# A change to a kernel

A Trainium2 kernel in raw Bass. Each change is traced through the code before it is run; then its result is given, and at the end why.

## The inputs

The reference program's inputs, by name, type and shape:

~~~text
x: float32 [1250, 1024]
src: int32 [21250]
dst: int32 [21250]
edge_weight: float32 [21250]
L0_gnn_bias: float32 [1024]
L1_gnn_rms_w: float32 [1024]
L1_gnn_W_down: float32 [1024, 256]
L1_gnn_Wl: float32 [256, 256]
L1_gnn_Wr: float32 [256, 256]
L1_gnn_att: float32 [4, 64]
L1_gnn_W_up: float32 [256, 1024]
L2_gnn_W: float32 [1024, 1024]
L2_gnn_b: float32 [1024]
L3_gnn_W_self0: float32 [1024, 1024]
L3_gnn_W_neigh0: float32 [1024, 1024]
L3_gnn_b0: float32 [1024]
L3_gnn_W_self1: float32 [1024, 1024]
L3_gnn_W_neigh1: float32 [1024, 1024]
L3_gnn_b1: float32 [1024]
~~~

## The kernel

This version passes the check below. Parts that the changes do not touch are left out, as marked.

~~~python
from contextlib import ExitStack
import concourse.bass as bass
from concourse import mybir
DT = mybir.dt
F32, F32R, I32 = DT.float32, DT.float32r, DT.int32
ALU = mybir.AluOpType
ACT = mybir.ActivationFunctionType
AX = mybir.AxisListType
P = 128
NODES, EDGES = 1250, 21250
FEAT, HID, HEADS = 1024, 256, 4
HEAD_DIM = HID // HEADS
BLOCKS = -(-NODES // P)
ROWS = BLOCKS * P
KB = FEAT // P
HALF = 512
PART = P // 2
QUAD = HALF // P
PAIR = 2 * P
SUB = 55
SUBS = -(-NODES // SUB)
SUB_TILES = 8
WINDOW = SUB_TILES * P
GROUP = 32
ROW_GROUPS = 6
FINE = 8
ROW_FINES = GROUP // FINE * ROW_GROUPS
ROW_EDGES = GROUP * ROW_GROUPS
ROUNDS = -(-P * ROW_EDGES // WINDOW)
EDGES_HELD = (ROUNDS + 1) * WINDOW + P * ROW_EDGES
CELL = 11
CELL_VIEW = 2 * P
CELL_COLS = CELL * BLOCKS
BATCH = 4
BATCHES = -(-NODES // (CELL * BATCH))
CELLS = BATCH * BATCHES
# ... lines 37 to 42 stand in the diff
FAR_EDGE = 32768.0
NO_NODE = 4 * ROWS
EPS = 1e-5
RMS_EPS = 1e-6
SLOPE = 0.2
BOUND = 40.0
BIG_ROOT = 2.0 ** 50
class Memory:
    def __init__(self, nc, ctx, stage):
        self.nc, self.ctx, self.stage, self.named, self.gathered = nc, ctx, stage, [], []
    def sb(self, name, shape, dtype=F32, side=None):
        return self.ctx.enter_context(self.nc.sbuf_tensor(f"{self.stage}_{name}", shape, dtype, side=side))
    def ps(self, name, shape):
        return self.ctx.enter_context(self.nc.psum_tensor(f"{self.stage}_{name}", shape, F32))
    def sem(self, name):
        self.named.append(self.ctx.enter_context(self.nc.semaphore(f"{self.stage}_{name}")))
        return self.named[-1]
    def sems(self, name, n=2):
        return [self.sem(f"{name}{i}") for i in range(n)]
    def block(self, gpsimd_works=False):
        self.ctx.callback(self.clear)
        return self.ctx.enter_context(self.nc.Block(no_gpsimd_drain=not gpsimd_works))
    def clear(self):
        numbers = sorted(sem.num for sem in self.named)
        ends = [n for n in numbers if n + 1 not in numbers]
        if self.gathered:
            low = min(sem.num for sem in self.gathered)
            self.nc.gpsimd.dma_reset(range(low, low + len(self.gathered)))
        for first, last in zip([n for n in numbers if n - 1 not in numbers], ends):
            self.nc.gpsimd.sem_clear(range(first, last + 1))
        self.nc.all_engine_barrier(sem_only=True)
def find_ranges(nc, dve, nodes, hit, spans, starts, count, groups):
    wide = [P, count, groups]
    nc.vector.tensor_tensor(hit[:, 0], nodes[:, 1, :].unsqueeze(2).to_broadcast(wide),
                            spans[:, 0, :].unsqueeze(1).to_broadcast(wide), ALU.is_ge)
    nc.vector.tensor_tensor(hit[:, 1], nodes[:, 0, :].unsqueeze(2).to_broadcast(wide),
                            spans[:, 1, :].unsqueeze(1).to_broadcast(wide), ALU.is_le)
    dve.drain()
    nc.vector.tensor_tensor(hit[:, 0], hit[:, 0], hit[:, 1], ALU.mult)
    dve.drain()
    nc.vector.tensor_tensor(hit[:, 1], hit[:, 0], starts[:, 1, :].unsqueeze(1).to_broadcast(wide), ALU.mult)
    nc.vector.tensor_tensor(hit[:, 0], hit[:, 0], starts[:, 0, :].unsqueeze(1).to_broadcast(wide), ALU.mult)
    dve.drain()
def setup(nc, io, g, edge_fields):
    with ExitStack() as ctx:
        m = Memory(nc, ctx, "setup")
        iota_i = m.sb("iota_i", [P, ROWS], I32)
        row_i = m.sb("row_i", [P, 1], I32)
        cell_i = m.sb("cell_i", [P, CELLS], I32)
        start_i = m.sb("start_i", [P, ROW_GROUPS], I32)
        row = g["row"]
        dst_held = m.sb("dst_held", [P, ROW_GROUPS, GROUP], I32)
        spans = m.sb("spans", [P, 2, ROW_GROUPS])
        starts = m.sb("starts", [P, 2, ROW_GROUPS])
        cell_nodes = m.sb("cell_nodes", [P, 2, CELLS])
        cell_hit = m.sb("cell_hit", [P, 2, CELLS, ROW_GROUPS])
        found = [m.sb(f"found{n}", [P, P]) for n in range(2)]
        most = [m.sb(f"most{n}", [P, 1]) for n in range(2)]
        cell_first = m.sb("cell_first", [P, 1])
        cell_span = m.sb("cell_span", [P, 1])
        rounds = m.sb("rounds", [1, 1])
        found_t = [m.ps(f"found_t{n}", [P, P]) for n in range(2)]
        most_t = m.ps("most_t", [1, P])
        ranges_loaded, made, ident_step, ident_made, iota_made = (
            m.sem(n) for n in "ranges_loaded made ident_step ident_made iota_made".split())
        found_ready, found_turned, most_ready, most_turned = (
            m.sem(n) for n in "found_ready found_turned most_ready most_turned".split())
        one_ready, row_made = m.sem("one_ready"), m.sem("row_made")
        block = m.block(gpsimd_works=True)
        @block.sync
        def _(sp):
            sp.dma_start(dst_held[:, :, :].rearrange("p g n -> p (g n)"), io["dst_by_row"])\
                .then_inc(ranges_loaded, 16)
        @block.gpsimd
        def _(pool):
            pool.iota(cell_i[:, :], pattern=[[CELL, CELLS]], base=0, channel_multiplier=0).then_inc(made, 1)
            pool.iota(start_i[:, :], pattern=[[GROUP, ROW_GROUPS]], base=0, channel_multiplier=ROW_EDGES)\
                .then_inc(made, 1)
            pool.iota(row_i[:, :], pattern=[[0, 1]], base=0, channel_multiplier=1).then_inc(made, 1)
# ... lines 122 to 126 left out
            for b in range(CLEARED_BY_POOL):
                pool.iota(g["weights_held"][0:CELL_COLS, b, :].bitcast(I32), pattern=[[0, BATCH * P]], base=0,
                          channel_multiplier=0)
            pool.wait_ge(row_made, 1)
            gather_fields(nc, g, edge_fields, g["fields_landed"])
        @block.scalar
        def _(act):
            act.wait_ge(one_ready, 1)
            for part in range(2):
                nc.scalar.activation(g["counts_t"][:, part * BLOCKS // 2:(part + 1) * BLOCKS // 2, :],
                                     g["one"][:, :].unsqueeze(2).to_broadcast([P, BLOCKS // 2, ROWS]), ACT.Copy,
                                     scale=0.0)
            nc.scalar.activation(g["weights_held"][0:CELL_COLS, CLEARED_BY_POOL:, :],
                                 g["one"][0:CELL_COLS, :].unsqueeze(2)
                                 .to_broadcast([CELL_COLS, WEIGHT_BATCHES - CLEARED_BY_POOL, BATCH * P]), ACT.Copy,
                                 scale=0.0)
        @block.vector
        def _(dve):
            nc.vector.memset(g["one"][:, :], 1.0).then_inc(one_ready, 1)
            nc.vector.memset(g["eps"][:, :], EPS)
            nc.vector.memset(g["rms_eps"][:, :], RMS_EPS)
            for n in range(2):
                nc.vector.memset(found[n][:, :], 0.0)
            dve.wait_ge(made, 3)
            nc.vector.tensor_copy(cell_nodes[:, 0, :], cell_i[:, :])
            nc.vector.tensor_copy(starts[:, 0, :], start_i[:, :])
            nc.vector.tensor_copy(row[:, :], row_i[:, :])
            dve.drain()
            nc.vector.tensor_scalar(cell_nodes[:, 1, :], cell_nodes[:, 0, :], float(CELL - 1), None, ALU.add)
            nc.vector.tensor_scalar(starts[:, 1, :], starts[:, 0, :], float(GROUP), None, ALU.add)
            nc.vector.tensor_scalar(g["cell_base"][:, :], row[:, :], float(CELL), None, ALU.mult)
            dve.drain()
            nc.vector.tensor_scalar(starts[:, 0, :], starts[:, 0, :], -1.0, FAR_EDGE, ALU.mult, ALU.add)
            dve.wait_ge(ranges_loaded, 16)
            nc.vector.tensor_reduce(spans[:, 0, :], dst_held[:, :, :], AX.X, ALU.min)
            nc.vector.tensor_reduce(spans[:, 1, :], dst_held[:, :, :], AX.X, ALU.max)
            dve.drain()
            find_ranges(nc, dve, cell_nodes, cell_hit, spans, starts, CELLS, ROW_GROUPS)
            for n in range(2):
                nc.vector.tensor_reduce(found[n][:, 0:CELLS], cell_hit[:, n], AX.X, ALU.max).then_inc(found_ready, 1)
            dve.wait_ge(iota_made, 1)
            nc.vector.tensor_copy(g["iota"][:, :], iota_i[:, :])
            dve.wait_ge(found_turned, 2)
            for n in range(2):
                nc.vector.tensor_reduce(most[n][:, :], found_t[n][:, :], AX.X, ALU.max)
            dve.drain()
            nc.vector.tensor_scalar(cell_first[:, :], most[0][:, :], -1.0, FAR_EDGE, ALU.mult, ALU.add)
            dve.drain()
            nc.vector.tensor_scalar(cell_first[:, :], cell_first[:, :], float(P * ROW_EDGES - GROUP), None, ALU.min)
            dve.drain()
            nc.vector.tensor_scalar(g["cell_row"][:, :], cell_first[:, :], 1.0 / GROUP, None, ALU.mult)\
                .then_inc(row_made, 1)
            nc.vector.tensor_tensor(cell_span[:, :], most[1][:, :], cell_first[:, :], ALU.subtract)\
                .then_inc(most_ready, 1)
            nc.vector.tensor_scalar(g["pick"][:, :, :],
                                    g["iota"][:, 0:QUADS * HEADS].unsqueeze(2).to_broadcast([P, QUADS * HEADS, PART]),
                                    row[:, :], None, ALU.is_equal)
            dve.wait_ge(most_turned, 1)
            nc.vector.tensor_reduce(rounds[:, :], most_t[:, :], AX.X, ALU.max)
            dve.drain()
            nc.vector.tensor_scalar(rounds[:, :], rounds[:, :], 1.0 / CELL_VIEW, 0.5 - 0.5 / CELL_VIEW, ALU.mult, ALU.add)
            dve.drain()
            nc.vector.tensor_scalar(rounds[:, :], rounds[:, :], 1.0, None, ALU.max)
            dve.drain()
            nc.vector.tensor_copy(g["rounds"][:, 0:1], rounds[:, :])
        @block.tensor
        def _(pe):
            pe.wait_ge(ident_made, 1)
            for n in range(2):
                pe.wait_ge(found_ready, n + 1)
                nc.tensor.transpose(found_t[n][:, :], found[n][:, :], g["ident"][:, :]).then_inc(found_turned, 1)
            pe.wait_ge(most_ready, 1)
            nc.tensor.matmul(most_t[:, :], cell_span[:, :], g["ident"][:, :], start=True, stop=True)\
                .then_inc(most_turned, 1)
def gather_fields(nc, g, edge_fields, landed):
    nc.gpsimd.indirect_dma_start(g["fields"][:, :, :].rearrange("g e f -> g (e f)"), None,
                                 edge_fields.rearrange("(r n) f -> r (n f)", n=GROUP),
                                 bass.IndirectOffsetOnAxis(g["cell_row"][0:CELLS, :], 0)).then_inc(landed, 16)
def load_table(nc, g, function):
# ... lines 206 to 214 stand in the diff
        m = Memory(nc, ctx, "build")
        fields = g["fields"]
        key, part, weight = (fields[:, :, n].bitcast(F32) for n in range(FIELDS))
        src_high = m.sb("src_high", [CELLS, CELL_VIEW], I32)
        edge_key = m.sb("edge_key", [P, CELLS, 2])
        edge_src = m.sb("edge_src", [P, CELLS, 2])
        edge_weight = m.sb("edge_weight", [P, CELLS, 2])
        key_hot = [m.sb(f"key_hot{s}", [P, 2 * BATCH, CELL_COLS], F32R) for s in range(2)]
        src_hot = [m.sb(f"src_hot{s}", [P, 2 * BATCH, P], F32R) for s in range(2)]
        src_weight = [m.sb(f"src_weight{s}", [P, 2 * BATCH, P]) for s in range(2)]
        ones = m.sb("ones", [P, P], F32R)
        unread = m.sb("unread", [P, 2, P])
        count_ps = [m.ps(f"count_ps{s}", [P, BATCH * CELL_COLS]) for s in range(2)]
        weight_ps = [m.ps(f"weight_ps{s}", [CELL_COLS, BATCH * P]) for s in range(2)]
        turn_ps = [m.ps(f"turn_ps{s}", [P, HALF]) for s in range(2)]
        degree_ps = m.ps("degree_ps", [P, 2, PAIR])
        next_landed, row_moved = m.sem("next_landed"), m.sem("row_moved")
        m.gathered = [next_landed]
        key_made, part_made, fields_turned, weight_turned, weight_kept = (
            m.sem(n) for n in "key_made part_made fields_turned weight_turned weight_kept".split())
        src_ready, key_ready, weighted_ready, counted, cells_done, added, weight_out = (
            m.sem(n) for n in "src_ready key_ready weighted_ready counted cells_done added weight_out".split())
        degrees_summed, degrees_taken, rooted, weight_stored, counts_stored = (
            m.sem(n) for n in "degrees_summed degrees_taken rooted weight_stored counts_stored".split())
        raw_ready = m.sems("raw_ready", KB)
        first_ready = m.sem("first_ready")
        block = m.block(gpsimd_works=True)
        @block.gpsimd
        def _(pool):
            nc.gpsimd.tensor_scalar(g["cell_row"][:, :], g["cell_row"][:, :], CELL_VIEW // GROUP, None, ALU.add)\
                .then_inc(row_moved, 1)
            pool.wait_ge(row_moved, 1)
            pool.wait_ge(fields_turned, 4)
            pool.wait_ge(weight_turned, 2)
            gather_fields(nc, g, edge_fields, next_landed)
            pool.wait_ge(next_landed, 16)
        @block.sync
        def _(sp):
            def load_weights(k):
# ... lines 254 to 274 stand in the diff
            sp.wait_ge(counts_stored, 16 * BLOCKS)
        @block.vector
        def _(dve):
            nc.vector.memset(ones[:, :].bitcast(F32), 1.0)
            dve.wait_ge(g["fields_landed"], 16)
            nc.vector.tensor_scalar(src_high[:, :], fields[:, :, 1], 7, None, ALU.logical_shift_right)
            nc.vector.tensor_scalar(key, fields[:, :, 0], g["cell_base"][0:CELLS, :], float(BLOCKS),
                                    ALU.subtract, ALU.mult)
            dve.drain()
            nc.vector.tensor_scalar(fields[:, :, 1], fields[:, :, 1], P - 1, None, ALU.bitwise_and)
            nc.vector.tensor_tensor(key, key, src_high[:, :], ALU.add).then_inc(key_made, 1)
            dve.drain()
            nc.vector.tensor_copy(part, fields[:, :, 1]).then_inc(part_made, 1)
            dve.wait_ge(fields_turned, 4)
            for n, held in enumerate((edge_key, edge_src)):
                nc.vector.tensor_copy(held[:, :, :].rearrange("p g t -> p t g"),
# ... lines 291 to 321 stand in the diff
                for j in range(2):
                    nc.vector.tensor_tensor_reduce(unread[:, j, :], degree_ps[:, pair % 2, j * P:(j + 1) * P],
                                                   g["ident"][:, :], 1.0, 0.0, ALU.mult, ALU.add,
                                                   g["degree"][:, 2 * pair + j:2 * pair + j + 1])\
                        .then_inc(degrees_taken, 1)
            mark_sources(0)
            for b in range(BATCHES):
# ... lines 329 to 335 stand in the diff
                for pair in range(BLOCKS // 2):
                    if pair_at[pair] + COUNT_LAG + 2 == b:
                        take_degrees(pair)
            for b in range(BATCHES - COUNT_LAG, BATCHES):
                add_counts(b)
            for pair in range(BLOCKS // 2):
                if pair_at[pair] + COUNT_LAG + 2 >= BATCHES:
                    take_degrees(pair)
            dve.drain()
            dve.sem_inc(rooted, 1)
            nc.vector.tensor_scalar(g["inverse"][:, :], g["degree"][:, :], 1.0, None, ALU.max)
            dve.drain()
            nc.vector.reciprocal(g["inverse"][:, :], g["inverse"][:, :])
            dve.wait_ge(rooted, 2)
            nc.vector.reciprocal(g["root"][:, :], g["root"][:, :])
        @block.scalar
        def _(act):
            load_table(nc, g, ACT.Copy)
            act.wait_ge(weight_turned, 2)
            nc.scalar.activation(edge_weight[:, :, :].rearrange("p g t -> p t g"),
# ... lines 356 to 366 stand in the diff
                last.then_inc(weighted_ready, 1)
# ... lines 368 to 378 stand in the diff
                .then_inc(rooted, 1)
        @block.tensor
        def _(pe):
            for n, (held, made) in enumerate(((key, key_made), (part, part_made))):
                pe.wait_ge(made, 1)
                for t in range(2):
                    nc.tensor.transpose(turn_ps[0][:, (2 * n + t) * CELLS:(2 * n + t + 1) * CELLS],
                                        held[:, t * P:(t + 1) * P], g["ident"][0:CELLS, 0:CELLS])\
                        .then_inc(fields_turned, 1)
            pe.wait_ge(g["fields_landed"], 16)
# ... lines 389 to 400 stand in the diff
                                                src_hot[s][:, 2 * c + t, :], key_hot[s][:, 2 * c + t, :],
# ... lines 402 to 410 stand in the diff
                                                    key_hot[s][:, 2 * c + t, :].bitcast(F32),
# ... lines 412 to 418 stand in the diff
                if pair >= 2:
                    pe.wait_ge(degrees_taken, 2 * (pair - 1))
                for a in range(BLOCKS):
                    last = nc.tensor.matmul(degree_ps[:, pair % 2, :], ones[:, :],
                                            g["counts_t"][:, a, pair * PAIR:(pair + 1) * PAIR],
                                            start=(a == 0), stop=(a == BLOCKS - 1))
                last.then_inc(degrees_summed, 1)
            pe.wait_ge(weight_kept, 1)
            for b in range(BATCHES + 1):
                if b < BATCHES:
                    add_cells(b)
                for pair in range(BLOCKS // 2):
                    if pair_at[pair] + COUNT_LAG + 1 == b:
                        add_degrees(pair)
            for pair in range(BLOCKS // 2):
                if pair_at[pair] + COUNT_LAG + 1 > BATCHES:
                    add_degrees(pair)
def gather_half(nc, got, src, a, xl_d, landed):
    for t in range(QUAD):
        nc.gpsimd.indirect_dma_start(got[:, t, :], None, xl_d,
                                     bass.IndirectOffsetOnAxis(src[:, a * QUAD + t:a * QUAD + t + 1], 0))\
            .then_inc(landed, 16)
def picked(g, first, end):
    return g["pick"][:, first:end, :].rearrange("p x n -> p (x n)")
def rows(dram, tile):
    return dram[bass.ds(tile * P, P), :]
class WeightSplit:
    def __init__(self, m, name, dram, width, blocks=KB, scale=None):
        self.dram, self.width, self.blocks, self.scale = dram, width, blocks, scale
        self.slots = blocks
        self.hi = m.sb(f"{name}_hi", [P, blocks, width], F32R)
        self.lo = m.sb(f"{name}_lo", [P, blocks, width], F32R)
        self.raw = m.sb(f"{name}_raw", [P, self.slots, width])
        self.raw_ready = m.sems(f"{name}_raw_ready", self.slots)
        self.raw_free = m.sem(f"{name}_raw_free")
        self.hi_ready = m.sem(f"{name}_hi_ready")
    def load(self, sp):
        for k in range(self.blocks):
            if k >= self.slots:
                sp.wait_ge(self.raw_free, k - self.slots + 1)
            sp.dma_start(self.raw[:, k % self.slots, :], self.dram[k * P:(k + 1) * P, :])\
                .then_inc(self.raw_ready[k % self.slots], 16)
    def high(self, act, nc, blocks=None):
        for k in blocks or range(self.blocks):
            act.wait_ge(self.raw_ready[k % self.slots], 16 * (k // self.slots + 1))
            scale = 1.0 if self.scale is None else self.scale[:, k:k + 1]
            nc.scalar.activation(self.hi[:, k, :], self.raw[:, k % self.slots, :], ACT.Copy, scale=scale)\
                .then_inc(self.hi_ready, 1)
    def low(self, dve, nc):
        for k in range(self.blocks):
            dve.wait_ge(self.hi_ready, k + 1)
            scale = 1.0 if self.scale is None else self.scale[:, k:k + 1]
            nc.vector.scalar_tensor_tensor(out=self.lo[:, k, :], in0=self.raw[:, k % self.slots, :], scalar=scale,
                                           in1=self.hi[:, k, :].bitcast(F32), op0=ALU.mult,
                                           op1=ALU.subtract).then_inc(self.raw_free, 1)
    def wait(self, pe, k):
        pe.wait_ge(self.raw_free, k + 1)
def product(nc, out, hi, lo, split, width=FEAT):
    step = min(width, HALF)
    for k in range(split.blocks):
        split.wait(nc.tensor, k)
        for t, (x, w) in enumerate(((hi, split.hi), (hi, split.lo), (lo, split.hi))):
            for a in range(0, width, step):
                last = nc.tensor.matmul(out[:, a:a + step], x[:, k, :], w[:, k, a:a + step],
                                        start=(k == 0 and t == 0),
                                        stop=(k == split.blocks - 1 and t == 2))
    return last
class Norm:
    def __init__(self, m):
        self.stats = m.sb("ln_stats", [P, 2, 6])
        self.mean_var = m.sb("ln_mean_var", [P, 2])
        self.rstd = m.sb("ln_rstd", [P, 1])
        self.var_ready, self.std_ready = m.sem("ln_var_ready"), m.sem("ln_std_ready")
    def root(self, act, nc, g, n):
        act.wait_ge(self.var_ready, n)
        nc.scalar.activation(self.rstd[:, :], self.mean_var[:, 1:2], ACT.Sqrt, bias=g["eps"][:, :])\
            .then_inc(self.std_ready, 1)
    def program(self, dve, nc, out, x, n):
        for h in range(2):
            nc.vector.bn_stats(self.stats[:, h, :], x[:, h * HALF:(h + 1) * HALF])
        dve.drain()
        nc.vector.bn_aggr(self.mean_var[:, :], self.stats[:, :, :]).then_inc(self.var_ready, 1)
        dve.wait_ge(self.std_ready, n)
        nc.vector.reciprocal(self.rstd[:, :], self.rstd[:, :])
# ... lines 503 to 505 left out
def front_stage(nc, g, io, w_hi, w_lo, xt_first, x1_d, xl_d, xr_d, loop_d, best, summed, first_src, first_got,
# ... lines 507 to 509 left out
    with ExitStack() as ctx:
# ... lines 511 to 570 left out
        def own_scores(engine, first, end, nodes=PART):
# ... lines 572 to 671 left out
        def _(pe):
            def multiply(tile, half):
                u = tile % 2
                passes = [(part, k) for part in range(3) for k in range(KB)]
                for n in range(half * len(passes) // 2, (half + 1) * len(passes) // 2):
# ... lines 677 to 684 left out
                    held, weight = ((xt_hi, w_hi), (xt_lo, w_hi), (xt_hi, w_lo))[part]
                    for a in range(0, FEAT, HALF):
                        last = nc.tensor.matmul(y_ps[:, a:a + HALF], held[u][:, k, :], weight[:, k, a:a + HALF],
# ... lines 688 to 698 left out
            def multiply_turned(tile):
                pe.wait_ge(s["yt_lo_ready"], tile + 1)
                pe.wait_ge(s["down_ready"], tile)
                product(nc, down_ps, yt_hi, yt_lo, w, width=HID).then_inc(s["down_whole"], 1)
# ... lines 703 to 709 left out
            def multiply_down(tile):
# ... lines 711 to 716 left out
                product(nc, xl_ps, dt_hi, dt_lo, left, width=HID)
                product(nc, xr_ps, dt_hi, dt_lo, right, width=HID).then_inc(s["xl_whole"], 1)
# ... lines 719 to 808 left out
        def _(dve):
# ... lines 810 to 816 left out
            def add_bias(tile):
                u = tile % 2
                dve.wait_ge(x_ready[u], 16 * (tile // 2 + 1))
                nc.vector.tensor_tensor(x[:, u, :], x[:, u, :], bias[:, :], ALU.add).then_inc(s["bias_added"], 1)
            def finish(tile):
# ... lines 822 to 828 left out
                nc.vector.tensor_tensor(y[:, u, :], y_ps[:, :], x[:, u, :], ALU.add).then_inc(s["y_ps_free"], 1)
# ... lines 830 to 851 left out
            def take_heads(tile):
# ... lines 853 to 857 left out
                nc.vector.tensor_tensor(loop_sum[:, :], xr_ps[:, :], xl[:, u, :], ALU.add)\
# ... lines 859 to 865 left out
                nc.vector.tensor_reduce(loop_score[:, u, :].rearrange("p (t k) -> p k t", t=2),
                                        loop_sum[:, :].rearrange("p (k t d) -> p k t d", k=KH, t=2),
                                        AX.X, ALU.add).then_inc(s["xr_whole"], 1)
            def begin_ranges():
# ... lines 870 to 877 left out
                nc.vector.tensor_scalar(sub_nodes[:, 1, :], sub_nodes[:, 0, :], float(SUB - 1), None, ALU.add)
                nc.vector.tensor_scalar(starts[:, 1, :], starts[:, 0, :], float(FINE), None, ALU.add)
                dve.drain()
                nc.vector.tensor_scalar(starts[:, 0, :], starts[:, 0, :], -1.0, FAR_EDGE, ALU.mult, ALU.add)
                dve.drain()
            def number_nodes():
# ... lines 884 to 886 left out
                nc.vector.tensor_copy(g["node"][:, :], node_i[:, :])
# ... lines 888 to 891 left out
                nc.vector.tensor_scalar(g["node"][:, :], g["node"][:, :], lower[:, :], 1.0, ALU.add, ALU.add)
                nc.vector.tensor_scalar(held_row[:, 0:1], row[:, :], lower[:, :], None, ALU.add)
# ... lines 894 to 896 left out
                nc.vector.tensor_scalar(g["node"][:, :], g["node"][:, :], held_row[:, 1:2], -1.0, ALU.mult, ALU.add)
                dve.drain()
                nc.vector.tensor_scalar(g["far_node"][:, :], g["node"][:, :], -BIG_ROOT, None, ALU.mult)
# ... lines 900 to 903 left out
            def limit_edges():
                dve.wait_ge(s["most_turned"], 1)
                nc.vector.tensor_scalar(edge_limits[:, 0:SUBS], most_t[:, 0:SUBS], -1.0, FAR_EDGE, ALU.mult, ALU.add)\
# ... lines 907 to 919 left out
                nc.vector.tensor_scalar(rounds[:, :], rounds[:, :], 1.0 / WINDOW, 0.5 - 0.5 / WINDOW, ALU.mult, ALU.add)
# ... lines 921 to 970 left out
def attention_stage(nc, g, src_d, dst_d, xl_d, xr_d, best, summed, x1_d, mixed_d, fetched, first_src, first_got,
# ... lines 972 to 979 left out
    with nc.Fori(0, rounds) as again, ExitStack() as ctx:
        m = Memory(nc, ctx, "attention")
        def slots(name, shape, dtype=F32, n=2):
# ... lines 983 to 1000 left out
        hot = slots("hot", [P, SUB_TILES + 1, SUB])
# ... lines 1002 to 1004 left out
        nothing = m.sb("nothing", [ROWS - SUB * SUBS, HEAD_DIM])
# ... lines 1006 to 1010 left out
        src_ready, dst_ready, xr_ready, raw_ready = (
# ... lines 1012 to 1033 left out
        def held(j, a):
# ... lines 1035 to 1046 left out
        def _(sp):
            def load(j):
# ... lines 1049 to 1053 left out
                if j >= 1:
                    sp.dma_start(src[j % 3][:, :], src_d[window].rearrange("(p t) -> p t", p=P))\
                        .then_inc(src_ready[j % 3], 16)
# ... lines 1057 to 1068 left out
                held = min(PART, 32 * ((ROWS - j * SUB) // 32))
                for part in range(2):
                    sp.dma_start(xr[j % 3][part * PART:part * PART + held, :].bitcast(F32),
                                 xr_d[part][j * SUB:j * SUB + held, :]).then_inc(xr_ready[j % 3], 16)
# ... lines 1073 to 1085 left out
            def load_ahead():
                for t, tile in enumerate(fetched.x):
# ... lines 1088 to 1090 left out
                for t, tile in enumerate(fetched.mixed):
# ... lines 1092 to 1103 left out
            for j in range(3, SUBS):
# ... lines 1105 to 1107 left out
                for k, visit in enumerate(FETCH_VISITS):
# ... lines 1109 to 1123 left out
        def _(pool):
            for j in range(SUBS):
                s = j % 3
                if j >= 1:
                    pool.wait_ge(src_ready[s], 16 * (j // 3 + (1 if s else 0)))
                for a in range(QUADS):
# ... lines 1130 to 1132 left out
                    if n >= 1:
                        gather_half(nc, held(j, a), src[s], a, xl_d, got_ready[n % GOT])
# ... lines 1135 to 1139 left out
        def _(pe):
            def messages(i):
# ... lines 1142 to 1151 left out
                for t in range(QUAD):
                    nc.tensor.matmul(message_ps[b][:, t * P:(t + 1) * P], held(j, a)[:, t, k * P:(k + 1) * P],
# ... lines 1154 to 1188 left out
            def mix(j, tiles):
                for t in tiles:
                    if t % QUAD == 0:
                        pe.wait_ge(weighed, QUADS * j + t // QUAD + 1)
                    last = nc.tensor.matmul(mix_ps[j % 2][0:2 * SUB, 0:HEADS * (HEAD_DIM + 1)],
                                            hot[j % 2][:, t:t + 2, :].rearrange("p t n -> p (t n)"),
# ... lines 1195 to 1205 left out
            def multiply_ahead(k):
                if k == 0:
                    pe.wait_ge(ahead_low, 1)
                for p, (turned_rows, w) in enumerate(((ahead_hi, fetched.up_hi), (ahead_hi, fetched.up_lo),
# ... lines 1210 to 1248 left out
        def _(act):
# ... lines 1250 to 1288 left out
            for i in range(LAST + 2 * UNITS):
# ... lines 1290 to 1296 left out
                if q == 0 and j in SPLIT_VISITS:
                    high(SPLIT_VISITS.index(j))
# ... lines 1299 to 1311 left out
        def _(dve):
# ... lines 1313 to 1341 left out
            def find_edges(j):
                dve.wait_ge(dst_ready[j % 4], 16 * (j // 4 + 1))
                shape = [P, SUB_TILES, SUB]
                nc.vector.tensor_tensor(hot[j % 2][:, 0:SUB_TILES, :], g["iota"][:, j * SUB:(j + 1) * SUB].unsqueeze(1)
# ... lines 1346 to 1351 left out
            def weigh(j, half):
# ... lines 1353 to 1355 left out
                nc.vector.tensor_tensor(weighted[b][:, tiles, :, 0:HEAD_DIM].rearrange("p t h d -> p (t h) d"),
                                        held(j, half)[:, :, :].rearrange("p t (h d) -> p (t h) d", h=HEADS),
# ... lines 1358 to 1360 left out
            def finish(j):
# ... lines 1362 to 1369 left out
                nc.vector.tensor_tensor(whole, mix_ps[b][0:SUB, 0:HEADS * (HEAD_DIM + 1)]
                                        .rearrange("p (h d) -> p h d", h=HEADS), whole, ALU.add).then_inc(summed_up, 1)
                dve.wait_ge(summed_up, j + 1)
                nc.vector.tensor_scalar(inverse[:, :], whole[:, :, HEAD_DIM], 1e-16, None, ALU.add).then_inc(guarded, 1)
# ... lines 1374 to 1386 left out
            def finish_ahead():
                dve.wait_ge(ahead_loaded, AHEAD_LOADS)
                dve.wait_ge(up_ahead, 1)
                for a in range(2):
                    half = first_x[:, a * HALF:(a + 1) * HALF]
                    nc.vector.tensor_tensor(half, message_ps[a][:, :], half, ALU.add)
# ... lines 1393 to 1406 left out
            for s in range(2):
                nc.vector.memset(hot[s][:, SUB_TILES, :], 0.0)
# ... lines 1409 to 1412 left out
            for i in range(LAST + 3 * UNITS):
# ... lines 1414 to 1431 left out
                if q == 3 and j in SPLIT_VISITS:
                    low(SPLIT_VISITS.index(j))
# ... lines 1434 to 1455 left out
def layers_stage(nc, g, io, mixed_d, x1_d, x2_d, x3_d, self_d, hidden_d, out_d, fetched):
# ... lines 1457 to 1472 left out
    def output(phase, t):
        return list(STORED).index(phase) * BLOCKS + t
    def turn_number(phase, t):
        return (0 if phase == GCN else 1 + TURNED.index(phase)) * BLOCKS + t
    def sum_number(phase, t):
        return SUMS.index(phase) * BLOCKS + t
    def raw_number(phase, k):
        return KB - SPLIT + list(WEIGHTS).index(phase) * KB + k if phase in WEIGHTS else k - SPLIT
    with ExitStack() as ctx:
# ... lines 1482 to 1525 left out
        def _(sp):
# ... lines 1527 to 1552 left out
            def load_bias(phase):
                before = SIDE_LOADS.index((phase, 0))
# ... lines 1555 to 1557 left out
            def load_rest(phase, t):
                before = REST_LOADS.index((phase, t))
# ... lines 1560 to 1566 left out
            def load_self(phase, t):
                stored(sp, SELF if phase == HIDDEN_SUM else SELF_NEXT, t)
                if t % 2:
                    sp.wait_ge(rest_free, REST_LOADS.index((phase, t)))
                    sp.dma_start(rest[:, :], rows(self_d, t)).then_inc(rest_ready, 16)
                else:
                    sp.wait_ge(side_free, SIDE_LOADS.index((phase, t)))
# ... lines 1574 to 1646 left out
        def _(pe):
# ... lines 1648 to 1658 left out
            def multiply_up(t):
# ... lines 1660 to 1662 left out
                for k in range(KH):
                    for p, (rows_in, w) in enumerate(((mixed_hi, fetched.up_hi), (mixed_hi, fetched.up_lo),
# ... lines 1665 to 1685 left out
            def multiply(phase, t, blocks):
# ... lines 1687 to 1692 left out
                for k in blocks:
                    if t == 0 and (phase != GCN or k >= SPLIT):
                        pe.wait_ge(w_low_ready, raw_number(phase, k) + 1)
                    for p, (rows_in, w) in enumerate(((hi, w_hi), (hi, w_lo), (lo, w_hi))):
# ... lines 1697 to 1770 left out
        def _(act):
            load_table(nc, g, ACT.Sqrt)
            def weight_high(phase, k):
# ... lines 1774 to 1778 left out
                elif phase != GCN and k < KB - 1:
                    act.wait_ge(w_free, TURNED.index(phase - 1) * (KB - 1) + k + 1)
# ... lines 1781 to 1789 left out
            def take_turned(phase, t):
# ... lines 1791 to 1793 left out
                if phase in TURNED and t == 0:
                    act.wait_ge(parts_free, TURNED.index(phase) + 1)
# ... lines 1796 to 1819 left out
            for phase in range(1, PHASES):
                for t in range(BLOCKS):
                    if phase in SUMS and t == LAST and phase + 1 in TURNED:
                        take_turned(phase + 1, 0)
                    if phase in NORMED:
                        norm.root(act, nc, g, NORMED.index(phase) * BLOCKS + t + 1)
# ... lines 1826 to 1835 left out
        def _(dve):
# ... lines 1837 to 1849 left out
            def take_dense(phase, t):
                n = unit(phase, t)
                dve.wait_ge(dense_high, (DENSE.index(phase) // 2) * BLOCKS + t + 1)
# ... lines 1853 to 1855 left out
            def add_loops(t):
                dve.wait_ge(counts_ready[t % 2], 16 * (t // 2 + 1))
                nc.vector.tensor_tensor(counts[t % 2][:, t, :], counts[t % 2][:, t, :].bitcast(F32), g["ident"][:, :],
                                        ALU.add).then_inc(loop_added, 1)
# ... lines 1860 to 1866 left out
            def normalise(phase, t, out):
                norm.program(dve, nc, out, out, NORMED.index(phase) * BLOCKS + t + 1).then_inc(y_ready, 1)
            def finish_up(t):
# ... lines 1870 to 1873 left out
                nc.vector.tensor_tensor(out, up_ps[:, :], up_tile(t), ALU.add).then_inc(up_free, 1)
                dve.drain()
                normalise(GCN, t, out)
            def finish_gcn(t):
                n = unit(GCN_SUM, t)
                out = output_slot(GCN_SUM, t)
                dve.wait_ge(side_ready, 16 * (SIDE_LOADS.index((GCN_SUM, 0)) + 1))
                dve.wait_ge(rest_ready, 16 * (REST_LOADS.index((GCN_SUM, t)) + 1))
                dve.wait_ge(multiplied, n + 1)
                nc.vector.scalar_tensor_tensor(out=out, in0=y_ps[n % 2][:, :], scalar=g["root"][:, t:t + 1],
                                               in1=side[:, :], op0=ALU.mult, op1=ALU.add).then_inc(y_ps_free, 1)
# ... lines 1885 to 1887 left out
                nc.vector.scalar_tensor_tensor(out=out, in0=out, scalar=0.0, in1=rest[:, :], op0=ALU.max,
                                               op1=ALU.add).then_inc(rest_free, 1)
                dve.drain()
                normalise(GCN_SUM, t, out)
            def finish_self(phase, t):
                n = unit(phase, t)
                out = output_slot(phase, t)
                dve.wait_ge(side_ready, 16 * (SIDE_LOADS.index((phase, 0)) + 1))
                dve.wait_ge(multiplied, n + 1)
                nc.vector.tensor_tensor(out, y_ps[n % 2][:, :], side[:, :], ALU.add).then_inc(y_ps_free, 1)
# ... lines 1898 to 1900 left out
                if phase == SELF_NEXT:
                    dve.wait_ge(rest_ready, 16 * (REST_LOADS.index((phase, t)) + 1))
                    nc.vector.tensor_tensor(out, out, rest[:, :], ALU.add).then_inc(rest_free, 1)
                    dve.drain()
                dve.sem_inc(y_ready, 1)
            def finish_sum(phase, t):
                n = unit(phase, t)
                out = output_slot(phase, t)
                if t % 2:
                    dve.wait_ge(rest_ready, 16 * (REST_LOADS.index((phase, t)) + 1))
                    own = rest
                else:
                    dve.wait_ge(side_ready, 16 * (SIDE_LOADS.index((phase, t)) + 1))
                    own = side
                dve.wait_ge(multiplied, n + 1)
                nc.vector.scalar_tensor_tensor(out=out, in0=y_ps[n % 2][:, :], scalar=g["inverse"][:, t:t + 1],
                                               in1=own[:, :], op0=ALU.mult, op1=ALU.add).then_inc(y_ps_free, 1)
# ... lines 1918 to 1923 left out
            def finish_last():
                n, number = unit(LAST_SUM, LAST), len(NORMED) * BLOCKS
                out = output_slot(LAST_SUM, LAST)
                dve.wait_ge(rest_ready, 16 * (REST_LOADS.index((LAST_SUM, LAST)) + 1))
                for h in range(2):
                    columns = slice(h * HALF, (h + 1) * HALF)
                    dve.wait_ge(half_summed, h + 1)
                    nc.vector.scalar_tensor_tensor(out=out[:, columns], in0=y_ps[n % 2][:, columns],
                                                   scalar=g["inverse"][:, LAST:LAST + 1], in1=rest[:, columns],
                                                   op0=ALU.mult, op1=ALU.add)
# ... lines 1934 to 1988 left out
def graph_layers(nc, io, out):
    def dram(name, shape):
        return nc.dram_tensor(name, shape, F32, kind="Internal").ap()
# ... lines 1992 to 1996 left out
    wt_d = dram("wt_d", [WEIGHT_BATCHES * BATCH * CELL, ROWS])
    with ExitStack() as ctx:
# ... lines 1999 to 2014 left out
        with ExitStack() as edges:
            m = Memory(nc, edges, "edges")
            g |= {
                "iota": m.sb("iota", [P, ROWS]),
                "node": m.sb("node", [P, SUBS]),
# ... lines 2020 to 2023 left out
                "row": m.sb("row", [P, 1]),
# ... lines 2025 to 2029 left out
            with ExitStack() as inner:
# ... lines 2031 to 2035 left out
                with ExitStack() as tables:
                    m = Memory(nc, tables, "held")
                    g["counts_t"] = m.sb("counts_t", [P, BLOCKS, ROWS], F32R)
                    g["fields"] = m.sb("fields", [CELLS, CELL_VIEW, FIELDS], I32)
                    g["weights_held"] = m.sb("weights_held", [P, WEIGHT_BATCHES, BATCH * P])
# ... lines 2041 to 2090 left out
~~~

## The check

Each version is built for the chip and then run in the instruction-level simulator with its race detector on. The run must end, and the outputs must be finite and agree with the reference within bounds. A version can fail by a data race, a semaphore race, a deadlock, NaN or inf, wrong values, a read of memory that it has not written, or a refusal by the build. The simulator fills memory that was never written with NaN and refuses most reads of bytes that still belong to an earlier tile.

## Change 1, to the kernel above

~~~diff
--- before.py
+++ after.py
@@ -37,6 +37,7 @@
 WEIGHT_BATCHES = -(-FEAT // (CELL * BATCH))
 CLEARED_BY_POOL = WEIGHT_BATCHES // 2
 CELL_ROUNDS = -(-P * ROW_EDGES // CELL_VIEW)
+EARLY_COUNTS, COUNTS_EVERY = 3, 6
 FIELDS = 3
 KH = HID // P
 QUADS = SUB_TILES // QUAD
@@ -206,9 +207,18 @@
     nc.scalar.activation(g["table_loaded"][:, :], g["one"][:, :], function)
 def build_graph(nc, g, edge_fields, wt_d, w_hi, w_lo, xt_first, xt_d):
     COUNT_LAG = 1
-    whole_at = [min(-(-(j + 1) * P // (CELL * BATCH)), BATCHES) for j in range(BLOCKS)]
-    pair_at = whole_at[1::2]
-    weights_at = [-(-(k + 1) * P // (CELL * BATCH)) for k in range(KB)]
+    order, unweighted = [], list(range(WEIGHT_BATCHES, BATCHES))
+    for b in range(WEIGHT_BATCHES):
+        order.append(b)
+        if b % COUNTS_EVERY == COUNTS_EVERY - 1 and len(unweighted) > BATCHES - WEIGHT_BATCHES - EARLY_COUNTS:
+            order.append(unweighted.pop(0))
+    order += unweighted
+    weights_until = [sum(b < WEIGHT_BATCHES for b in order[:n]) for n in range(BATCHES + 1)]
+    def batches_until(node):
+        return 1 + max(n for n, b in enumerate(order) if b * CELL * BATCH < node)
+    whole_at = [batches_until((j + 1) * P) for j in range(BLOCKS)]
+    pair_at = [max(whole_at[j:j + 2]) for j in range(0, BLOCKS, 2)]
+    weights_at = [batches_until((k + 1) * P) for k in range(KB)]
     high_at = [at + 3 for at in weights_at]
     rounds = nc.values_load(g["rounds"][0:1, 0:1], min_val=1, max_val=CELL_ROUNDS)
     with nc.Fori(0, rounds), ExitStack() as ctx:
@@ -254,21 +264,21 @@
                 sp.dma_start(w_lo[:, k, :].bitcast(F32), wt_d[k * P:(k + 1) * P, 0:FEAT]).then_inc(raw_ready[k], 16)
             sp.dma_start(xt_first[:, :, :].rearrange("p b n -> p (b n)"), rows(xt_d, 0))\
                 .then_inc(first_ready, 16)
-            for b in range(BATCHES):
+            for n, b in enumerate(order):
                 if b < WEIGHT_BATCHES:
-                    sp.wait_ge(weight_out, b + 1)
-                if b in weights_at:
-                    sp.wait_ge(weight_stored, 16 * b)
+                    sp.wait_ge(weight_out, weights_until[n + 1])
+                if n in weights_at:
+                    sp.wait_ge(weight_stored, 16 * weights_until[n])
                 if b < WEIGHT_BATCHES:
                     sp.dma_start(wt_d[b * BATCH * CELL:(b + 1) * BATCH * CELL, :]
                                  .rearrange("(c n) (a s) -> (n a) c s", c=BATCH, s=P),
                                  g["weights_held"][0:CELL_COLS, b, :].rearrange("p (c s) -> p c s", c=BATCH))\
                         .then_inc(weight_stored, 16)
-                if b in weights_at:
-                    load_weights(weights_at.index(b))
+                if n in weights_at:
+                    load_weights(weights_at.index(n))
                 for j in range(BLOCKS):
-                    if whole_at[j] == b + 1:
-                        sp.wait_ge(added, b + 1)
+                    if whole_at[j] == n + 1:
+                        sp.wait_ge(added, n + 1)
                         sp.dma_start(g["counts_d"][j * P:(j + 1) * P, :].rearrange("p (a n) -> p a n", n=P),
                                      g["counts_t"][:, :, j * P:(j + 1) * P].bitcast(F32)).then_inc(counts_stored, 16)
             sp.wait_ge(first_ready, 16)
@@ -291,31 +301,33 @@
                                       turn_ps[0][:, n * 2 * CELLS:(n + 1) * 2 * CELLS]
                                       .rearrange("p (t g) -> p t g", t=2))
             dve.drain()
-            def mark(hot, held, b, width, ready):
+            def mark(hot, held, n, width, ready):
+                b = order[n]
                 wide = [P, 2 * BATCH, width]
                 nc.vector.tensor_tensor(
                     hot[:, :, :], g["iota"][:, 0:width].unsqueeze(1).to_broadcast(wide),
                     held[:, b * BATCH:(b + 1) * BATCH, :].rearrange("p g t -> p (g t)").unsqueeze(2).to_broadcast(wide),
                     ALU.is_equal).then_inc(ready, 1)
-            def mark_sources(b):
-                if b >= 2:
-                    dve.wait_ge(counted, b - 1)
-                    dve.wait_ge(weighted_ready, min(b - 1, WEIGHT_BATCHES))
-                mark(src_hot[b % 2], edge_src, b, P, src_ready)
-            def mark_keys(b):
-                if b >= 2:
-                    dve.wait_ge(cells_done, b - 1)
-                mark(key_hot[b % 2], edge_key, b, CELL_COLS, key_ready)
-            def add_counts(b):
+            def mark_sources(n):
+                if n >= 2:
+                    dve.wait_ge(counted, n - 1)
+                    dve.wait_ge(weighted_ready, weights_until[n - 1])
+                mark(src_hot[n % 2], edge_src, n, P, src_ready)
+            def mark_keys(n):
+                if n >= 2:
+                    dve.wait_ge(cells_done, n - 1)
+                mark(key_hot[n % 2], edge_key, n, CELL_COLS, key_ready)
+            def add_counts(n):
+                b = order[n]
                 nodes = slice(b * BATCH * CELL, (b + 1) * BATCH * CELL)
                 held = g["counts_t"][:, :, nodes]
-                dve.wait_ge(counted, b + 1)
-                nc.vector.tensor_tensor(held, count_ps[b % 2][:, :].rearrange("p (n a) -> p a n", a=BLOCKS),
+                dve.wait_ge(counted, n + 1)
+                nc.vector.tensor_tensor(held, count_ps[n % 2][:, :].rearrange("p (n a) -> p a n", a=BLOCKS),
                                         held.bitcast(F32), ALU.add).then_inc(added, 1)
-            def add_weights(b):
-                held = g["weights_held"][0:CELL_COLS, b, :]
-                dve.wait_ge(cells_done, b + 1)
-                nc.vector.tensor_tensor(held, weight_ps[b % 2][:, :], held, ALU.add).then_inc(weight_out, 1)
+            def add_weights(n):
+                held = g["weights_held"][0:CELL_COLS, order[n], :]
+                dve.wait_ge(cells_done, n + 1)
+                nc.vector.tensor_tensor(held, weight_ps[n % 2][:, :], held, ALU.add).then_inc(weight_out, 1)
             def take_degrees(pair):
                 dve.drain()
                 dve.wait_ge(degrees_summed, pair + 1)
@@ -329,7 +341,7 @@
                 mark_keys(b)
                 if b + 1 < BATCHES:
                     mark_sources(b + 1)
-                if 1 <= b <= WEIGHT_BATCHES:
+                if b >= 1 and order[b - 1] < WEIGHT_BATCHES:
                     add_weights(b - 1)
                 if b >= COUNT_LAG:
                     add_counts(b - COUNT_LAG)
@@ -356,11 +368,11 @@
                                  turn_ps[1][:, 0:2 * CELLS].rearrange("p (t g) -> p t g", t=2), ACT.Copy)\
                 .then_inc(weight_kept, 1)
             act.wait_ge(weight_kept, 1)
-            def weigh_hot(b):
-                s = b % 2
-                act.wait_ge(src_ready, b + 1)
-                if b >= 2:
-                    act.wait_ge(cells_done, b - 1)
+            def weigh_hot(n):
+                b, s = order[n], n % 2
+                act.wait_ge(src_ready, n + 1)
+                if n >= 2:
+                    act.wait_ge(cells_done, n - 1)
                 for t in range(2 * BATCH):
                     last = nc.scalar.activation(src_weight[s][:, t, :], src_hot[s][:, t, :].bitcast(F32), ACT.Copy,
                                                 scale=edge_weight[:, b * BATCH + t // 2, t % 2:t % 2 + 1])
@@ -368,11 +380,11 @@
             def split_weights(k):
                 act.wait_ge(raw_ready[k], 16)
                 nc.scalar.activation(w_hi[:, k, :], w_lo[:, k, :].bitcast(F32), ACT.Copy)
-            for b in range(BATCHES):
-                if b < WEIGHT_BATCHES:
-                    weigh_hot(b)
+            for n in range(BATCHES + 3):
+                if n < BATCHES and order[n] < WEIGHT_BATCHES:
+                    weigh_hot(n)
                 for k in range(KB):
-                    if high_at[k] == b:
+                    if high_at[k] == n:
                         split_weights(k)
             act.wait_ge(rooted, 1)
             nc.scalar.activation(g["root"][:, :], g["degree"][:, :], ACT.Sqrt, bias=g["one"][:, :])\
@@ -389,12 +401,12 @@
             for t in range(2):
                 nc.tensor.transpose(turn_ps[1][:, t * CELLS:(t + 1) * CELLS], weight[:, t * P:(t + 1) * P],
                                     g["ident"][0:CELLS, 0:CELLS]).then_inc(weight_turned, 1)
-            def add_cells(b):
-                s = b % 2
-                pe.wait_ge(src_ready, b + 1)
-                pe.wait_ge(key_ready, b + 1)
-                if b >= 2:
-                    pe.wait_ge(added, b - 1)
+            def add_cells(n):
+                b, s = order[n], n % 2
+                pe.wait_ge(src_ready, n + 1)
+                pe.wait_ge(key_ready, n + 1)
+                if n >= 2:
+                    pe.wait_ge(added, n - 1)
                 for c in range(BATCH):
                     for t in range(2):
                         last = nc.tensor.matmul(count_ps[s][:, c * CELL_COLS:(c + 1) * CELL_COLS],
@@ -402,9 +414,9 @@
                                                 start=(t == 0), stop=(t == 1))
                 last.then_inc(counted, 1)
                 if b < WEIGHT_BATCHES:
-                    pe.wait_ge(weighted_ready, b + 1)
-                    if b >= 2:
-                        pe.wait_ge(weight_out, b - 1)
+                    pe.wait_ge(weighted_ready, weights_until[n + 1])
+                    if n >= 2:
+                        pe.wait_ge(weight_out, weights_until[n - 1])
                     for c in range(BATCH):
                         for t in range(2):
                             last = nc.tensor.matmul(weight_ps[s][:, c * P:(c + 1) * P],
@@ -412,7 +424,7 @@
                                                     src_weight[s][:, 2 * c + t, :], start=(t == 0), stop=(t == 1))
                     last.then_inc(cells_done, 1)
                 else:
-                    pe.wait_ge(counted, b + 1)
+                    pe.wait_ge(counted, n + 1)
                     pe.sem_inc(cells_done, 1)
             def add_degrees(pair):
                 pe.wait_ge(added, pair_at[pair])
~~~

### Trace

1. The hunks, in order.
 - New constants `EARLY_COUNTS, COUNTS_EVERY = 3, 6`.
 - `order`, `weights_until`, `batches_until`, and new `whole_at`, `pair_at`, `weights_at`.
 - Sync loop over `order`: waits on `weight_out`, `weight_stored`, `added`; stores to `wt_d` and `counts_d`.
 - Vector helpers by position `n`: `src_hot`, `key_hot`, `count_ps`, `weight_ps`, `counts_t`, `weights_held`.
 - Vector loop condition for `add_weights`.
 - Scalar `weigh_hot(n)`: `src_weight`, `weighted_ready`.
 - Scalar loop lengthened to `BATCHES + 3`.
 - Tensor `add_cells(n)`: the same waits by position, and `cells_done`.
 - `add_degrees` and `take_degrees` are unedited but driven by the new `pair_at`.

2. Numbers. BLOCKS = 10, BATCHES = 29, WEIGHT_BATCHES = 24, CELL*BATCH = 44. `unweighted` starts as 24..28, and a pop needs length above 29-24-3 = 2. At b = 5, 11 and 17 it pops 24, 25 and 26; at b = 23 the length is 2, so nothing. `order` is 0-5, 24, 6-11, 25, 12-17, 26, 18-23, 27, 28. Positions 6, 13, 20, 27 and 28 carry no weights. Each batch appears once, 29 in all.

3. Derived lists. `whole_at` = 3, 6, 10, 13, 17, 20, 24, 27, 27, 29. `pair_at` = 6, 13, 20, 27, 29; before, it was 6, 12, 18, 24, 29. `weights_at` = 3, 6, 10, 13, 17, 20, 24, 27. `high_at` = 6, 9, 13, 16, 20, 23, 27, 30. The Scalar loop reaches 31, so k = 7 at 30 is met.

4. Does a weight load read `wt_d` rows not yet stored? At n = 6, `sp.wait_ge(weight_stored, 16 * weights_until[n])` asks for 96, six stores, nodes below 264; block 1 ends at 256. At n = 13 it asks for 12 stores, 528 against 512. At n = 27 it asks for 24 stores, 1056 against 1024. The wait precedes the store of position n, so exactly that many stores have been issued and the total cannot be filled by a later DMA. Closed.

5. Are `counts_d` blocks stored whole? At n = 26 blocks 7 and 8 both wait for `added` 27. Block 8 needs batches 23 to 26, at positions 26, 6, 13 and 20. Batch 27 starts at node 1188, past 1152. Block 9 waits for 29. `added` rises once per `add_counts`, in Vector order. Closed.

6. Slot reuse. `mark_sources(n)` waits `counted` n-1 and `weights_until[n-1]` weighings, so both readers of position n-2 are done. At n = 8, six weighings are asked for: batches 0-5, while position 6 was never weighed. PE's `weight_out` wait at n = 8 is also six, and `weight_ps[0]` was last used at position 4. `count_ps` is freed by `added` n-1, `src_weight` and `key_hot` by `cells_done` n-1. Closed.

7. Can `cells_done` be reached out of order now that a weighted batch follows a `sem_inc`? Before `pe.sem_inc(cells_done, 1)` stands `pe.wait_ge(counted, n + 1)`. The Trainium skill's TensorE page states that matmuls complete in program order, so position n-1's weight matmuls and their increment precede it. Position n+1's increments come from matmuls issued after it. Closed.

8. Deadlock? Scalar at loop 23 waits `raw_ready[5]`, loaded by Sync at n = 20. That needs `added` 20 and `weight_out` 18, so Vector trip 20 and PE `add_cells(19)`. Those need weighings already issued before trip 23. At loop 30 no weighing remains behind the wait. No cycle.

9. The degree schedule. PE runs `add_degrees(pair)` at `pair_at + 2`: trips 8, 15, 22, 29, and pair 4 (31 > 29) after the loop. Vector runs `take_degrees` at `pair_at + 3`: trips 9, 16, 23, while pairs 3 and 4 (30 and 32, not below 29) go after the loop. Every pair is summed and taken once.

10. `degree_ps` is `[P, 2, PAIR]` fp32: 2 × 256 × 4 = 2048 bytes per partition, the size of one bank, so both halves fit one bank. Its guard is `pe.wait_ge(degrees_taken, 2 * (pair - 1))`, which frees only the half of pair-2. Does anything keep PE from writing one half while Vector reads the other? The PSUM page of the Trainium skill says two engines on one bank and quadrant collide even at disjoint columns, and that guarding must be by bank.

11. Before the change, the order came indirectly. `take_degrees(3)` ran at trip 24+3 = 27. `add_degrees(4)` waited `added` 29, incremented by `add_counts(28)`, which Vector issued after the trips and so after the reads of pair 3. Earlier pairs are held by `key_ready`: PE trip `pair_at[p]+2` needs a mark that Vector issues after the previous take. With the new numbers, `take_degrees(0)` at 9 precedes mark 15, 16 precedes 22, and 23 precedes 29's place after `add_cells(28)`. Pairs 0 to 3 remain ordered.

12. Pairs 3 and 4 after the change. PE at trip 29 sums pair 3 into half 1, increments `degrees_summed` to 4, then enters `add_degrees(4)`. That waits `degrees_taken` 6, met by pairs 0 to 2 (the last at Vector trip 23), and `added` 29. On Vector `add_counts(28)` now stands before `take_degrees(3)`, so `added` 29 says nothing about pair 3 being read. Vector's two `tensor_tensor_reduce` reads of `degree_ps[:, 1, ...]` wait only for `degrees_summed` 4. PE's ten matmuls into `degree_ps[:, 0, :]` start right after the sum that released those reads. Nothing orders them; both touch all quadrants of one bank.

13. Values and memory. No buffer grows, and the operands keep their kinds. The bytes of the two halves differ, so the clash is one of bank, not of stale data in the same bytes.

14. Weighing. The reordered slots, stores and loads close on their semaphores. The unordered pair is `take_degrees(3)` against `add_degrees(4)`, produced by `pair_at[3]` moving from 24 to 27, so that its take falls behind `add_counts(28)`. It lies on every schedule's unordered set, and both sides become ready almost together. The forecast is a PSUM bank conflict reported as a data race; the remaining doubt is whether the two halves are judged by bank.

Verdict before the run: it fails with a data race (chance of passing: 14 in 100).

### Result

The version failed with a data race.

~~~text
PsumBankConflict: PSUM bank conflict (core 0): DVE READ(build_degree_ps) and the earlier PE WRITE(build_degree_ps) both use PSUM bank 6, partitions 0-31, and nothing orders them: the earlier instruction is PE instruction #483 and engine DVE is only synchronized with PE instructions through #473.
Prior Instruction I-1488 :  PE Matmult out=[dt.float32@build_degree_ps_set:[[512, 128], [1, 256]]] in=[dt.float32r@held_counts_t_set+12544:[[12800, 128], [1, 256]], dt.float32r@build_ones_set:[[128, 128], [1, 128]]] start_tensor_calc=False stop_tensor_calc=True tile_size=(128, 128) tile_position=(0, 0)  update:S[build_degrees_summed]++1
Current Instruction I-579 : DVE TENSOR_TENSOR_REDUCE wait:S[build_degrees_summed]>=4 out=[dt.float32@build_unread_set:[[256, 128], [1, 128]], dt.float32@all_degree_set+6:[[10, 128], [1, 1]]] in=[dt.float32@build_degree_ps_set+256:[[512, 128], [1, 128]], dt.float32@all_ident_set:[[128, 128], [1, 128]], 0, 1] isa_opcode=174 verify=True op_name=TENSOR_TENSOR_REDUCE rd1_en=True subdim=0 shape=CustomDveShape.TTSS imm2=0.0 row=1 perf_max=0 stateful=False 
~~~

## Trying a fix

Step 12 found it: I-579 waits for four sums and reads pair 3 at offset 256 (degree column 6); PE #483, counts_t offset 12544 = 9 × 1280 + 1024, ends pair 4's ten matmuls after #473. PE must wait until the preceding pair is taken.

~~~diff
--- before.py
+++ after.py
@@ -429,6 +429,6 @@
             def add_degrees(pair):
                 pe.wait_ge(added, pair_at[pair])
-                if pair >= 2:
-                    pe.wait_ge(degrees_taken, 2 * (pair - 1))
+                if pair >= 1:
+                    pe.wait_ge(degrees_taken, 2 * pair)
                 for a in range(BLOCKS):
                     last = nc.tensor.matmul(degree_ps[:, pair % 2, :], ones[:, :],
~~~

Before pair 4, PE now waits for `degrees_taken` 8, so both reads of pair 3 precede the next write to the bank. Those reads need only `degrees_summed` 4, which PE has already issued, and `added` 29 comes earlier on Vector, so no cycle appears. Earlier waits of 2, 4 and 6 are met by trips 9, 16 and 23. No space is added. A second fault in the reordered batches, or one in lines left out, is the remaining risk. Chance of passing: 90 in 100.

The patched version passed the check.

The run confirms that the stricter wait orders the reads of each pair before the sums of the next, with no deadlock and correct values; the patched version was not run on a chip. It cures the fault and keeps the new order of the batches. It gives up only the overlap of pair 4's sums with the reads of pair 3, which the same quadrants of one bank do not allow; the earlier pairs were already ordered, as step 11 shows.

## Why change 1 failed

The deciding rule is that of the Trainium skill's PSUM page: guard by bank × quadrant, not by address. It reports wrong data when TensorE writes collide with VectorE reads, even at disjoint columns, so on a chip the reads of pair 3 could return wrong data if the two overlap. Before the change, `take_degrees(3)` stood ahead of `add_counts(28)`, so the wait on `added` covered what the loose guard left open between pairs 3 and 4.

The trace in hindsight. The forecast before the change was run was right, and steps 10 to 12 decided it. The message settles the doubt left in step 14: the two halves are judged by bank. The patched version, with only this guard tightened, passed, so the check named no second fault.

To carry over. When a change reorders or delays work, check each PSUM bank that two engines use in the same quadrant: a wait that frees only some of its columns may have been safe through another semaphore's place in the order, and between engines PSUM must be guarded by bank × quadrant.
